# A change to a kernel

A Trainium2 kernel in raw Bass. Each change is traced through the code before it is run; then its result is given, and at the end why.

## The inputs

The reference program's inputs, by name, type and shape:

~~~text
L0_attn_x: float32 [4, 2048, 256]
L0_attn_rkv_w: float32 [1536, 256]
L0_attn_out_w: float32 [256, 512]
L0_attn_time_decay: float32 [256]
L0_attn_time_first: float32 [256]
L0_attn_time_decay_rev: float32 [256]
L0_attn_time_first_rev: float32 [256]
L0_ffn_gate_w: float32 [32, 256]
L0_ffn_gate_b: float32 [32]
L0_ffn_w1: float32 [32, 257, 1024]
L0_ffn_w2: float32 [32, 1025, 256]
L1_attn_wq: float32 [256, 256]
L1_attn_wk: float32 [256, 256]
L1_attn_wv: float32 [256, 256]
L1_ffn_router_prob: float32 [4, 512, 4]
L1_ffn_norm_w: float32 [256]
L1_ffn_norm_b: float32 [256]
L1_ffn_q_w: float32 [256, 256]
L1_ffn_q_b: float32 [256]
L1_ffn_k_w: float32 [256, 256]
L1_ffn_k_b: float32 [256]
L1_ffn_v_w: float32 [256, 256]
L1_ffn_v_b: float32 [256]
L1_ffn_o_w: float32 [256, 256]
L1_ffn_o_b: float32 [256]
~~~

## The kernel

This version passes the check below. Parts that the changes do not touch are left out, as marked.

~~~python
from contextlib import ExitStack
import concourse.bass as bass
from concourse import mybir
F32 = mybir.dt.float32
F32R = mybir.dt.float32r
ALU = mybir.AluOpType
ACT = mybir.ActivationFunctionType
AX_X = mybir.AxisListType.X
P = 128
B, T, D = 4, 2048, 256
TOK = B * T
GT = 512
J = GT // P
NG = TOK // GT
CC = D // P
EPS = 1e-5
def wait(eng, sem, value, step=None):
    if isinstance(value, int):
        if value > 0:
            eng.wait_ge(sem, value)
        return
    eng.wait_ge(sem, value)
    if step is not None:
        eng.sem_inc(step, 1)
def peeled(eng, n, body, last=False):
    body(0)
    end = n - 1 if last else n
    if end > 1:
        with eng.Fori(1, end) as i:
            body(i)
    if last:
        body(n - 1)
# ... lines 33 to 37 left out
    def __init__(self, eng, sem, per_round, step=None):
        self.eng, self.sem, self.per, self.step = eng, sem, per_round, step
# ... lines 40 to 48 left out
    def link(self, ins, apart=False):
# ... lines 50 to 53 left out
class Mem:
# ... lines 55 to 60 left out
    def sb(self, name, shape, dt=F32):
        return self.ctx.enter_context(self.nc.sbuf_tensor(f"{self.tag}_{name}", shape, dt))
    def ps(self, name, shape, dt=F32):
        return self.ctx.enter_context(self.nc.psum_tensor(f"{self.tag}_{name}", shape, dt))
    def sem(self, name):
        self.sems.append(self.nc.alloc_semaphore(name=f"{self.tag}_{name}"))
        return self.sems[-1]
def group(v, g):
    if isinstance(g, int):
        return v[g]
    n = len(v.shape)
    axes = " ".join("abcdef"[:n - 1])
    return v[bass.ds(g, 1)].rearrange(f"o {axes} -> (o a) {' '.join('abcdef'[1:n - 1])}")
# ... lines 74 to 78 left out
        ins = nc.vector.bn_stats(stats[:, j, :], src[:, j, :])
    ch.link(ins, apart=True)
    for j in range(J):
        ins = nc.vector.bn_aggr(mv[:, j, :], stats[:, j, :])
# ... lines 83 to 88 left out
        ins = nc.vector.tensor_scalar(dst[:, j, :], src[:, j, :], mv[:, j, 0:1], rstd[:, j:j + 1],
                                      ALU.subtract, ALU.mult)
    return ins
def phase_norm_x(nc, x_v, ident_d, xnT_d):
    with ExitStack() as ctx:
# ... lines 94 to 96 left out
        XT = [m.sb(f"XT{u}", [P, CC, GT]) for u in range(2)]
# ... lines 98 to 102 left out
        ident = m.sb("ident", [P, P])
        PT = [m.ps(f"PT{u}", [P, CC, GT]) for u in range(2)]
        loaded = [m.sem(f"loaded{u}") for u in range(2)]
        stored = [m.sem(f"stored{u}") for u in range(2)]
        const_ld, half_set, var_ready, rstd_ready, xn_ready = (m.sem(n) for n in (
            "const_ld", "half_set", "var_ready", "rstd_ready", "xn_ready"))
        turned, evac, dve_chain, pool_chain, dve_step, pool_step = (m.sem(n) for n in (
# ... lines 110 to 112 left out
        R = NG // 2
# ... lines 114 to 116 left out
            def body(i):
                for u in range(2):
                    wait(sp, xn_ready, 2 * i + u - 1)
                    sp.dma_start(X[u][:, :, :], group(x_v, 2 * i + u)).then_inc(loaded[u], 16)
# ... lines 121 to 124 left out
            def body(i):
                ch.start(i)
                for u in range(2):
                    g = 2 * i + u
                    wait(dve, loaded[u], 16 * i + 16)
                    ln_stats(nc, ch, X[u], stats, mv, var_ready)
                    wait(dve, rstd_ready, g + 1)
                    wait(dve, turned, g - 1)
                    ln_apply(nc, X[u], mv, rstd, XN[u]).then_inc(xn_ready, 1)
# ... lines 134 to 139 left out
            def body(i):
                ch.start(i)
                for u in range(2):
                    g = 2 * i + u
                    wait(pool, xn_ready, g)
                    wait(pool, var_ready, g + 1, pool_step)
                    ln_rstd(nc, ch, mv, veps, rstd, nhalf, rstd_ready)
# ... lines 147 to 150 left out
            def body(i):
                for u in range(2):
                    g = 2 * i + u
                    wait(pe, xn_ready, g + 1)
                    wait(pe, evac, g - 1)
                    for c in range(CC):
                        for j in range(J):
                            ins = nc.tensor.transpose(PT[u][:, c, j * P:(j + 1) * P],
                                                      XN[u][:, j, c * P:(c + 1) * P], ident[:, :])
                    ins.then_inc(turned, 1)
# ... lines 161 to 163 left out
            def body(i):
                for u in range(2):
                    g = 2 * i + u
                    wait(act, turned, g + 1)
                    wait(act, stored[u], 16 * i)
                    nc.scalar.activation(XT[u][:, :, :], PT[u][:, :, :], ACT.Copy).then_inc(evac, 1)
                    wait(act, evac, g + 1)
                    act.dma_start(group(out_v, g), XT[u][:, :, :]).then_inc(stored[u], 16)
# ... lines 172 to 174 left out
def phase_attention(nc, tag, H, DH, scale, qk_d, v_d, out_d, ident_d):
    N = B * H
    NBLK = T // P
    W = 512
    NCH = T // W
    NQ = 3 * DH
# ... lines 181 to 239 left out
    with ExitStack() as ctx:
# ... lines 241 to 250 left out
        ident = m.sb("ident", [P, P])
# ... lines 252 to 265 left out
        const_ld, preset, ring_put, ring_got, nm_ready, nmr_split, nmr_ready, mrow = (m.sem(n) for n in (
# ... lines 267 to 289 left out
        def _(sp):
            sp.dma_start(ident[:, :], ident_d).then_inc(const_ld, 16)
            sp.wait_ge(preset, NBUF)
            def load(it, s):
# ... lines 294 to 304 left out
            def m_row(it, s):
                wait(sp, nmr_ready, it + 1, sp_step)
                for h in HALVES:
                    for a in range(2):
                        row = h + NQ + a
                        sp.dma_start(QT[s % NBUF][row:row + 1, :].bitcast(F32),
                                     NMR[:, a, :].bitcast(F32)).then_inc(mrow, 16)
            def store(it, s, seq):
                if TWO:
                    wait(sp, ring_got, seq + 1, sp_step)
                    sp.dma_start(group(out_d, it), O[s % 2][:, :, :]).then_inc(ostored[s % 2], 16)
                    return
                wait(sp, norm_done, it + 1, sp_step)
                for c in range(NCH):
                    sp.dma_start(group(out_d, it)[:, c * W:(c + 1) * W],
                                 O[s % 2][c * DH:(c + 1) * DH, :]).then_inc(ostored[s % 2], 16)
# ... lines 321 to 335 left out
        def _(pool):
# ... lines 337 to 344 left out
            def m_parts(it, seq):
# ... lines 346 to 349 left out
                nc.gpsimd.tensor_tensor(NMR[:, 1, :], NMF[:, :], NMR[:, 0, :].bitcast(F32),
                                        ALU.subtract).then_inc(nmr_ready, 1)
            def add(it, s, i):
# ... lines 353 to 355 left out
                nc.gpsimd.tensor_tensor(SUM[i % 2][:, :, :], PB[:, a:a + NCH, :],
                                        PB[:, b:b + NCH, :], ALU.add).then_inc(sum_done, 1)
# ... lines 358 to 372 left out
        def _(pe):
            pe.wait_ge(const_ld, 16)
# ... lines 375 to 386 left out
            def max_turn(it, seq, r):
                wait(pe, nm_ready, it + 1)
                wait(pe, ring_got, seq - RING + 1, pe_step)
                nc.tensor.transpose(MX[r][0:NBLK, 0, 0:P], NM[:, :], ident[:, :]).then_inc(ring_put, 1)
# ... lines 391 to 407 left out
            def sums(it, s, i):
                if i == 0:
                    wait(pe, ls_ready, it)
                wait(pe, sum_done, PAIRS * it + i + 1)
                for c in range(NCH):
                    ins = nc.tensor.matmul(L[c * VW:(c + 1) * VW, :], ONES[:, :], SUM[i % 2][:, c, :],
                                           start=(i == 0), stop=(i == PAIRS - 1))
                ins.then_inc(l_done, 1)
# ... lines 416 to 427 left out
            def outputs(n, s, t):
                for kb in range(NBLK):
                    if value_step(kb) == t:
                        values(n, s, kb)
                for i in range(0 if TWO else PAIRS):
                    if sum_step(i) == t:
                        sums(n, s, i)
# ... lines 435 to 452 left out
        def _(act):
            def exps(it, s, t):
# ... lines 455 to 459 left out
                nc.scalar.activation(PB[:, t % NPB, :], SP_[(NSB * s + t) % NSR][:, :],
                                     ACT.Exp, scale=scale).then_inc(exp_done, 1)
            def put_values(it, s):
# ... lines 463 to 465 left out
                nc.scalar.activation(AVS[s % 2][:, :], AV[:, :], ACT.Copy).then_inc(avs_ready, 1)
            def put_sums(it):
                wait(act, rec_done, NCH * it)
                wait(act, l_done, PAIRS * (it + 1))
                nc.scalar.activation(LS[:, :], L[:, :], ACT.Copy).then_inc(ls_ready, 1)
# ... lines 471 to 483 left out
        def _(dve):
# ... lines 485 to 498 left out
            def normalise_turned(it, s, seq, r):
# ... lines 500 to 502 left out
                nc.vector.reciprocal(REC[s % 2][:, :, :], FO[:, :, :, DH]).then_inc(rec_done, 1)
                wait(dve, rec_done, it + 1)
                wait(dve, ostored[s % 2], 8 * NSTORE * it - 8 * NSTORE * (s % 2))
                nc.vector.tensor_tensor(out, FO[:, :, :, 0:DH],
                                        REC[s % 2][:, :, :].to_broadcast([P, W // P, NCH, DH]),
                                        ALU.mult).then_inc(ring_got, 1)
            def invert(it, s, q):
# ... lines 510 to 512 left out
                part = slice(q * W // NCH, (q + 1) * W // NCH)
                nc.vector.reciprocal(REC[s % 2][:, part], LS[:, part]).then_inc(rec_done, 1)
            def normalise(it, s):
# ... lines 516 to 518 left out
                nc.vector.tensor_tensor(O[s % 2][:, :], AVS[s % 2][:, :], REC[s % 2][:, :],
                                        ALU.mult).then_inc(norm_done, 1)
# ... lines 521 to 525 left out
            def outputs(n, s, t):
                for q in range(NCH):
                    if sum_step(PAIRS - 1) + 3 + 2 * q == t:
                        invert(n, s, q)
                if sum_step(PAIRS - 1) + 3 + 2 * NCH == t:
                    normalise(n, s)
            def window(n, s):
                for t in range(NSB):
                    tile = tile_at(t)
                    if tile and later(n, tile[0]):
                        maxima(n + tile[0], tile[1], *place(n, s, "max", tile))
                    if not TWO:
                        for unit in running(n, s, t):
                            outputs(*unit)
                    if TWO and t == OUT_STEP and (not isinstance(n, int) or n > 0):
                        normalise_turned(n - 1, s + NBUF - 1, *place(n, s, "out"))
                    if t == TURN_AT and later(n, 1):
                        take_turned(n + 1, *place(n, s, "turn"))
            rounds(dve, window)
            if TWO:
                normalise_turned(N - 1, N - 1, TAIL, TAIL % RING)
# ... lines 547 to 576 stand in the diff
        ROW = {0: 1, 1: 2, 2: 0}
        def span(dr, c):
# ... lines 579 to 733 stand in the diff
def phase_rows(nc, tag, src_kind, src, x_d, xnew_d, ident_d, post_kind, post, xn_d=None):
    E4 = T // GT
    NL = 3 if post_kind == "sliced" else 2
    H, DH = (HEADS1, DH1) if post_kind == "rope" else (HEADS2, DH2)
    with ExitStack() as ctx:
        m = Mem(nc, ctx, tag)
        X = [m.sb(f"X{u}", [P, J, D]) for u in range(2)]
        XN = [m.sb(f"XN{u}", [P, J, D]) for u in range(2)]
        TMP = m.sb("TMP", [P, J, D])
        XT = [m.sb(f"XT{u}", [P, CC, GT]) for u in range(2)]
        stats, mv, veps, rstd = ([m.sb(f"{q}{k}", [P, J] + e) for k in range(NL)]
                                 for q, e in (("stats", [6]), ("mv", [2]), ("veps", []), ("rstd", [])))
        nhalf = m.sb("nhalf", [P, J])
        ident = m.sb("ident", [P, P])
        PT = m.ps("PT", [P, CC, GT])
        if src_kind != "heads":
            PA = m.ps("PA", [P, J, D])
# ... lines 751 to 753 left out
        elif src_kind == "experts":
# ... lines 755 to 758 left out
        if post_kind == "gate":
# ... lines 760 to 762 left out
            PG = m.ps("PG", [EXPERTS, GT])
# ... lines 764 to 769 left out
        if post_kind == "rope":
# ... lines 771 to 776 left out
            PQ = m.ps("PQ", [P, GT])
        if post_kind == "sliced":
            XI = [m.sb(f"XI{u}", [P, J, D]) for u in range(2)]
            NW = m.sb("NW", [P, 2, D])
            BC = m.sb("BC", [P, 2, CC])
# ... lines 782 to 787 left out
        (const_ld, half_set, vb_set, a_done, var, rs, xnew, xn_ready, xi_ready, turned, xt,
         proj, vproj, post_done, v_done, chain, pool_chain, ro, qk_put, qk_got, hi_done,
         split_done, step, pstep, sstep, pe_step) = (m.sem(n) for n in names)
        a_ld, x_ld, x_st, n_st, l_st = ([m.sem(f"{n}{u}") for u in range(2)]
# ... lines 792 to 800 left out
        def before(b, e, k=1):
# ... lines 802 to 807 left out
        def _(sp):
            def const(dst, ap):
                sp.dma_start(dst, ap).then_inc(const_ld, 16)
# ... lines 811 to 826 left out
            def load(b, e):
# ... lines 828 to 833 left out
                elif src_kind == "experts":
                    wb = group(src[0], b)
                    sp.dma_start(A[u][:, :], wb[:, e * GT:(e + 1) * GT]).then_inc(a_ld[u], 16)
                    sp.dma_start(A2[u][:, :], group(src[1], b)).then_inc(a_ld[u], 16)
# ... lines 838 to 842 left out
                sp.dma_start(X[u][:, :, :], group(tokens(x_d), g)).then_inc(x_ld[u], 16)
            def store(b, e):
                g, u = E4 * b + e, e % 2
                wait(sp, xnew, g + 1, sstep)
                sp.dma_start(group(tokens(xnew_d), g), X[u][:, :, :]).then_inc(x_st[u], 16)
                if xn_d is not None:
                    wait(sp, xn_ready, g + 1, sstep)
                    sp.dma_start(group(tokens(xn_d), g), XN[u][:, :, :]).then_inc(n_st[u], 16)
# ... lines 851 to 867 left out
            def body(b):
                for e in range(E4):
                    load(b, e)
                    if before(b, e):
                        store(*before(b, e))
                        if before(b, e, LAG):
                            store_post(*before(b, e, LAG))
# ... lines 875 to 884 left out
        def _(pool):
# ... lines 886 to 895 left out
            def ln_scale(b, e, k):
                r = NL * (E4 * b + e) + k
                wait(pool, var, r + 1, pstep)
                nc.gpsimd.tensor_scalar(veps[k][:, :], mv[k][:, :, 1], EPS, None,
                                        ALU.add).then_inc(pool_chain, 1)
# ... lines 901 to 903 left out
            def split(b, e, ks):
                g, u = E4 * b + e, e % 2
                for k in ks:
# ... lines 907 to 911 left out
                    nc.gpsimd.tensor_tensor(LO[u][:, k, :], QF[k % 2][:, :], HI[u][:, k, :].bitcast(F32),
                                            ALU.subtract).then_inc(split_done, 1)
            def body(b):
                for e in range(E4):
                    turned_qk = before(b, e, 2) if post_kind == "rope" else None
                    ln_scale(b, e, 0)
                    if turned_qk:
                        split(*turned_qk, range(0, 2))
                    for k in range(1, NL):
                        ln_scale(b, e, k)
                    if turned_qk:
                        split(*turned_qk, range(2, 4))
# ... lines 924 to 928 left out
        def _(pe):
            pe.wait_ge(const_ld, 16 * NCONST)
# ... lines 931 to 955 left out
            def project(b, e):
                g, u = E4 * b + e, e % 2
                wait(pe, xt, g + 1)
                if post_kind == "gate":
# ... lines 960 to 963 left out
                    ins.then_inc(proj, 1)
                    return
                if post_kind == "rope":
                    for j in range(J):
# ... lines 968 to 972 left out
                        ins.then_inc(proj, 1)
# ... lines 974 to 1010 left out
            def body(b):
                for e in range(E4):
                    if e == 0 and isinstance(b, int) and b == 0:
                        source(b, e)
                    if before(b, e):
                        project(*before(b, e))
                    if following(b, e, E4):
                        source(*following(b, e, E4))
                    turn(b, e)
# ... lines 1020 to 1025 left out
        def _(act):
# ... lines 1027 to 1035 left out
            def post_act(b, e):
# ... lines 1037 to 1043 left out
                if post_kind == "sliced":
                    wait(act, l_st[u], stored_by(b, e))
                    for a in range(2):
                        wait(act, proj, 2 * g + a + 1)
                        for c in range(CC):
                            nc.scalar.activation(HI[u][:, 2 * a + c, :], PO[a][:, c, :], ACT.Identity,
                                                 bias=BC[:, a, c:c + 1]).then_inc(hi_done, 1)
# ... lines 1051 to 1065 left out
            def body(b):
                for e in range(E4):
                    if before(b, e):
                        post_act(*before(b, e))
                    copy_turned(b, e)
# ... lines 1071 to 1178 left out
def phase_experts(nc, lg_d, xn_d, w1_d, w2_d, pick_d, ident_d, w_d, o_d):
# ... lines 1180 to 1184 left out
    with ExitStack() as ctx:
# ... lines 1186 to 1202 left out
        OS = m.sb("OS", [P, EG, D])
        ident = m.sb("ident", [P, P])
# ... lines 1205 to 1214 left out
        w1_ld, w2_ld, x_ld = ([m.sem(f"{n}{u}") for u in range(2)] for n in ("w1_ld", "w2_ld", "x_ld"))
# ... lines 1216 to 1219 left out
        def part(v, eg, k):
# ... lines 1221 to 1224 left out
        def _(sp):
# ... lines 1226 to 1231 left out
            def load(eg, u):
                wait(sp, h_put, eg - 1, sp_step)
                for k in range(4):
                    sp.dma_start(W1[u][:, k, :, :], part(w1_v, eg, k)).then_inc(w1_ld[u], 16)
                wait(sp, o_put, eg - 1, sp_step)
                for k in range(4):
                    sp.dma_start(W2[u][:, k, :, :], part(w2_v, eg, k)).then_inc(w2_ld[u], 16)
            for eg in range(2):
                load(eg, eg)
            for b in range(2, B):
                sp.wait_ge(xb_used, b - 1)
                sp.dma_start(XB[b % 2][:, :, :], xb_v[b]).then_inc(x_ld[b % 2], 16)
# ... lines 1244 to 1255 left out
        def _(dve):
# ... lines 1257 to 1260 left out
            nc.vector.reciprocal(rtotal[:, :], total[:, :]).then_inc(soft, 1)
            dve.wait_ge(soft, 1)
            nc.vector.tensor_scalar(LG[:, :], LG[:, :], rtotal[:, 0:1], None, ALU.mult).then_inc(soft, 1)
# ... lines 1264 to 1268 left out
            nc.vector.tensor_tensor(LG[:, :], LG[:, :], RP[:, :], ALU.subtract).then_inc(w_done, 1)
# ... lines 1270 to 1277 left out
            dve.wait_ge(const_ld, 64)
            def round_(eg):
# ... lines 1280 to 1290 left out
                for k in range(4):
                    dst = OS[32 * k:32 * k + B, eg, :] if isinstance(eg, int) else \
                        OS[32 * k:32 * k + B, bass.ds(eg, 1), :].rearrange("p a d -> p (a d)")
                    nc.vector.tensor_copy(dst, PO[32 * k:32 * k + B, 0:D]).then_inc(o_got, 1)
# ... lines 1295 to 1309 left out
        def _(pe):
            pe.wait_ge(const_ld, 64)
# ... lines 1312 to 1320 left out
            for b in range(B):
                pe.wait_ge(x_ld[b % 2], 16 * (b // 2 + 1))
# ... lines 1323 to 1354 left out
            def body(i):
                for u in range(2):
                    round_(2 * i + u, u, i)
            peeled(pe, EG // 2, body)
def phase_out(nc, ao_d, ow_d, ob_d, xl_d, x_d, out_d):
    E4 = T // GT
    with ExitStack() as ctx:
# ... lines 1362 to 1374 left out
        (const_ld, half_set, a_done, summed, chain, var, rs, xnew,
         pool_chain, step, pstep, sstep, pe_step) = (m.sem(n) for n in names)
        a_ld, x_ld, z_ld, x_st = ([m.sem(f"{n}{u}") for u in range(2)] for n in ("a_ld", "x_ld", "z_ld", "x_st"))
# ... lines 1378 to 1381 left out
        def _(sp):
            for dst, ap in ((OW[:, :, :], ow_d.rearrange("(c p) n -> p c n", p=P)),
                            (OB[:, :], ob_d.partition_broadcast(P))):
                sp.dma_start(dst, ap).then_inc(const_ld, 16)
            def load(b, e):
                g, u = E4 * b + e, e % 2
                ab = group(ao_d.rearrange("(b c h) d t -> b (h d) c t", b=B, c=CC), b)
                wait(sp, a_done, g - 1, sstep)
                sp.dma_start(AT[u][:, :, :], ab[:, :, e * GT:(e + 1) * GT]).then_inc(a_ld[u], 16)
                wait(sp, xnew, g - 1, sstep)
                sp.dma_start(Z[u][:, :, :], group(tokens(xl_d), g)).then_inc(z_ld[u], 16)
                wait(sp, x_st[u], nth(b, e) - 16, sstep)
                sp.dma_start(X[u][:, :, :], group(tokens(x_d), g)).then_inc(x_ld[u], 16)
            def body(b):
                for e in range(E4):
                    load(b, e)
# ... lines 1398 to 1401 left out
        def _(pe):
            pe.wait_ge(const_ld, 32)
            def body(b):
                for e in range(E4):
                    g, u, mm = E4 * b + e, e % 2, D >> e
                    chunks = [(c, min(P, mm - c * P)) for c in range(CC) if mm > c * P]
                    wait(pe, a_ld[u], nth(b, e), pe_step)
                    wait(pe, summed, g, pe_step)
                    for j in range(J):
                        for c, k in chunks:
                            ins = nc.tensor.matmul(PA[:, j, 0:mm], AT[u][0:k, c, j * P:(j + 1) * P], OW[0:k, c, 0:mm],
                                                   start=(c == 0), stop=(c == len(chunks) - 1))
                    ins.then_inc(a_done, 1)
            peeled(pe, B, body)
        @block.scalar
        def _(act):
            def body(b):
                for e in range(E4):
                    g, u = E4 * b + e, e % 2
                    if e > 0 or not isinstance(b, int) or b > 0:
                        store(g - 1, 1 - u)
            def store(g, u):
                wait(act, xnew, g + 1)
                act.dma_start(group(tokens(out_d), g), X[u][:, :, :]).then_inc(x_st[u], 16)
# ... lines 1426 to 1428 left out
        def _(pool):
            nc.gpsimd.memset(nhalf[:, :], -0.5).then_inc(half_set, 1)
            pool.wait_ge(half_set, 1)
            def body(b):
                for e in range(E4):
                    g = E4 * b + e
                    wait(pool, var, g + 1, pstep)
                    nc.gpsimd.tensor_scalar(veps[:, :], mv[:, :, 1], EPS, None, ALU.add).then_inc(pool_chain, 1)
                    wait(pool, pool_chain, g + 1)
                    nc.gpsimd.tensor_tensor(rstd[:, :], veps[:, :], nhalf[:, :], ALU.pow).then_inc(rs, 1)
            peeled(pool, B, body)
        @block.vector
        def _(dve):
            ch = Chain(dve, chain, 3 * E4, step)
            dve.wait_ge(const_ld, 32)
            def body(b):
                ch.start(b)
                for e in range(E4):
                    g, u, mm = E4 * b + e, e % 2, D >> e
                    wait(dve, z_ld[u], nth(b, e))
                    ch.link(nc.vector.tensor_tensor(Z[u][:, :, 0:mm], Z[u][:, :, 0:mm],
                                                    OB[:, 0:mm].unsqueeze(1).to_broadcast([P, J, mm]), ALU.add))
                    wait(dve, a_done, g + 1)
                    nc.vector.tensor_tensor(Z[u][:, :, 0:mm], Z[u][:, :, 0:mm], PA[:, :, 0:mm],
                                            ALU.add).then_inc(summed, 1)
                    wait(dve, summed, g + 1, step)
# ... lines 1455 to 1457 left out
                    wait(dve, x_ld[u], nth(b, e))
                    nc.vector.tensor_tensor(X[u][:, :, :], X[u][:, :, :], TMP[:, :, :], ALU.add).then_inc(xnew, 1)
                ch.end()
            peeled(dve, B, body)
def sandwich(nc, d, out_d):
    def dram(name, shape):
        return nc.dram_tensor(name, shape, F32, kind="Internal").ap()
    xnT = dram("xnT", [CC, P, TOK])
    ycat = dram("ycat", [2 * CC, P, TOK])
    x1, xn2, x2, x3, xl = (dram(n, [TOK, D]) for n in ("x1", "xn2", "x2", "x3", "xl"))
    logits, routed = (dram(n, [B, EXPERTS, T]) for n in ("logits", "routed"))
    expert_out = dram("expert_out", [B, EXPERTS, D])
    qk1 = dram("qk1", [2, 2, B * HEADS1, DH1, T])
    v1 = dram("v1", [B * HEADS1, P, T // P, 32])
    ao1 = dram("ao1", [B * HEADS1, P, T // P, DH1])
    qk2 = dram("qk2", [2, 2, B * HEADS2, DH2, T])
    v2 = dram("v2", [B * HEADS2, P, T // P, 32])
# ... lines 1475 to 1481 stand in the diff
    phase_rows(nc, "r4", "experts", (routed, expert_out), x1, x2, ident, "rope", (d["wqkv1"], d["rope"], qk1, v1))
    phase_attention(nc, "at1", HEADS1, DH1, 1.0, qk1, v1, ao1, ident)
    phase_rows(nc, "r6", "heads", (ao1,), x2, x3, ident,
               "sliced", (d["wqkv2"], d["bias2"], d["norm_w"], d["norm_b"], qk2, v2), xn_d=xl)
    phase_attention(nc, "at2", HEADS2, DH2, D ** -0.5, qk2, v2, ao2, ident)
    phase_out(nc, ao2, d["o_w"], d["o_b"], xl, x3, out_d)
def kernel(**inputs):
    import numpy as _np
    import concourse.bacc as _bacc
    from concourse.bass_utils import run_bass_kernel_spmd as _run
    a = {k: _np.asarray(v) for k, v in inputs.items()}
    def columns(name):
        return _np.stack([a[name], a[name + "_rev"]]).reshape(2 * CC, P).T
    def selector(dh):
        width = 32 if dh + 1 <= 32 else 64
        return (_np.arange(P)[:, None] % width == _np.arange(dh + 1)[None, :]).astype(_np.float32)
    freq = (1.0 / 10000.0 ** (_np.arange(0, DH1, 2, dtype=_np.float32) / DH1)).astype(_np.float32)
    angle = _np.outer(_np.arange(T, dtype=_np.float32), freq)
    rope = _np.stack([_np.cos(angle), _np.sin(angle)], 1)
    rope = _np.stack([rope * DH1 ** -0.5, rope], 2).reshape(T // P, P, 2, 2, DH1 // 2)
    arrays = {
        "x": a["L0_attn_x"].reshape(TOK, D),
        "rkv_w": a["L0_attn_rkv_w"].T,
        "decay": columns("L0_attn_time_decay"),
        "first": columns("L0_attn_time_first"),
        "out_w": a["L0_attn_out_w"].T,
        "gate_w": a["L0_ffn_gate_w"].T,
# ... lines 1509 to 1511 left out
        "wqkv1": _np.concatenate([a["L1_attn_wq"].T, a["L1_attn_wk"].T, a["L1_attn_wv"].T], 1),
        "wqkv2": _np.concatenate([a["L1_ffn_q_w"].T, a["L1_ffn_k_w"].T, a["L1_ffn_v_w"].T], 1),
# ... lines 1514 to 1531 left out
    result = _run(nc, [feed], core_ids=[0]).results[0]["out_0"]
    return result.reshape(B, T, D)
~~~

## The check

Each version is built for the chip and then run in the instruction-level simulator with its race detector on. The run must end, and the outputs must be finite and agree with the reference within bounds. A version can fail by a data race, a semaphore race, a deadlock, NaN or inf, wrong values, a read of memory that it has not written, or a refusal by the build. The simulator fills memory that was never written with NaN and refuses most reads of bytes that still belong to an earlier tile.

## Change 1, to the kernel above

~~~diff
--- before.py
+++ after.py
@@ -547,30 +547,30 @@
             else:
                 for t in range(NSB, 2 * NSB):
                     outputs(N - 1, N - 1, t)
-def phase_wkv(nc, xnT_d, wT_d, decay_d, first_d, ycat_d):
+def phase_wkv(nc, xnT_d, wT_d, decay_d, first_d, ident_d, ycat_d):
     TC = 1024
     UNITS = [(dr, h, c) for dr in range(2) for h in range(CC) for c in range(T // TC)]
     NU = len(UNITS)
+    R_MAX = 2.0 ** 50
     with ExitStack() as ctx:
         m = Mem(nc, ctx, "wkv")
+        def pair(name, width=TC):
+            return [m.sb(f"{name}{u}", [P, width]) for u in range(2)]
         WT = m.sb("WT", [P, CC, 6 * D])
-        XT = m.sb("XT", [P, CC, T])
-        K, V, R = ([m.sb(f"{q}{u}", [P, TC]) for u in range(4)] for q in "KVR")
-        MN, NUM, DEN = ([m.sb(f"{q}{u}", [P, TC + 1]) for u in range(2)] for q in ("MN", "NUM", "DEN"))
-        E1S, E2S, E1, E2, EV, T2, Y = ([m.sb(f"{q}{u}", [P, TC]) for u in range(2)]
-                                       for q in ("E1S", "E2S", "E1", "E2", "EV", "T2", "Y"))
-        T1 = m.sb("T1", [P, TC])
-        T3 = m.sb("T3", [P, TC])
-        decay = m.sb("decay", [P, 2 * CC])
-        w = m.sb("w", [P, 2 * CC])
-        u_ = m.sb("u", [P, 2 * CC])
+        XT = [m.sb(f"XT{u}", [P, CC, T]) for u in range(2)]
+        V, ER, DL, E1S, E2S, E1, E2, EV, T2, T1, PD, G, Y = (pair(q) for q in (
+            "V", "ER", "DL", "E1S", "E2S", "E1", "E2", "EV", "T2", "T1", "PD", "G", "Y"))
+        MN, NUM, DEN = (pair(q, TC + 1) for q in ("MN", "NUM", "DEN"))
+        decay, w, u_, nc_ = (m.sb(q, [P, 2 * CC]) for q in ("decay", "w", "u", "nc"))
+        ident = m.sb("ident", [P, P])
         PQ = [m.ps(f"PQ{q}", [P, TC]) for q in range(3)]
-        const_ld, x_ld, w_exp, w_ready, proj, evac, mscan, dd = (m.sem(n) for n in (
-            "const_ld", "x_ld", "w_exp", "w_ready", "proj", "evac", "mscan", "dd"))
-        pd, relu, ex, pv, beta, chain, stored0, stored1, step = (m.sem(n) for n in (
-            "pd", "relu", "ex", "pv", "beta", "chain", "stored0", "stored1", "step"))
-        stored = [stored0, stored1]
-        mrec = m.sem("recip")
+        NP = m.ps("NP", [P, TC])
+        const_ld, w_exp, w_ready, proj, v_got, r_got, mscan, dd, relu, ex = (m.sem(n) for n in (
+            "const_ld", "w_exp", "w_ready", "proj", "v_got", "r_got", "mscan", "dd", "relu", "ex"))
+        pv, carry, num_done, den_done, t1_done, t3_done, d_done, er_min, p_done, n_put, lnd, g_done, y_done = (
+            m.sem(n) for n in ("pv", "carry", "num_done", "den_done", "t1_done", "t3_done", "d_done", "er_min",
+                               "p_done", "n_put", "lnd", "g_done", "y_done"))
+        stored, x_ld = ([m.sem(f"{q}{u}") for u in range(2)] for q in ("stored", "x_ld"))
         x_v = xnT_d.rearrange("c p (b t) -> b p c t", t=T)
         y_v = ycat_d.rearrange("q p (b t) -> b q p t", t=T)
         block = ctx.enter_context(nc.Block())
@@ -579,155 +579,212 @@
             return c * TC if dr == 0 else T - (c + 1) * TC
         def timed(ap, dr):
             return ap if dr == 0 else ap[:, ::-1]
+        def back(b, n, k):
+            if n >= k:
+                return b, n - k
+            return None if isinstance(b, int) and b == 0 else (b - 1, NU + n - k)
+        def after(b, n, k):
+            if n + k < NU:
+                return b, n + k
+            return None if isinstance(b, int) and b == B - 1 else (b + 1, n + k - NU)
         @block.sync
         def _(sp):
             sp.dma_start(WT[:, :, :], wT_d.rearrange("(c p) m -> p c m", p=P)).then_inc(const_ld, 16)
             sp.dma_start(decay[:, :], decay_d).then_inc(const_ld, 16)
             sp.dma_start(u_[:, :], first_d).then_inc(const_ld, 16)
+            sp.dma_start(ident[:, :], ident_d).then_inc(const_ld, 16)
+            def load(b):
+                sp.dma_start(XT[b % 2][:, :, :], x_v[b]).then_inc(x_ld[b % 2], 16)
             def store(b, n):
                 dr, h, c = UNITS[n]
-                yb = group(y_v, b)
-                wait(sp, beta, NU * b + n + 1)
-                sp.dma_start(yb[dr * CC + h, :, span(dr, c):span(dr, c) + TC],
+                wait(sp, y_done, NU * b + n + 1)
+                sp.dma_start(y_v[b][dr * CC + h, :, span(dr, c):span(dr, c) + TC],
                              Y[n % 2][:, :]).then_inc(stored[n % 2], 16)
-            def body(b):
-                wait(sp, proj, 3 * NU * b)
-                sp.dma_start(XT[:, :, :], group(x_v, b)).then_inc(x_ld, 16)
-                if not isinstance(b, int) or b > 0:
-                    store(b - 1, NU - 1)
-                for n in range(NU - 1):
+            load(0)
+            for b in range(B):
+                for n in range(NU):
+                    if n == 0 and b + 1 < B:
+                        wait(sp, proj, 3 * NU * b)
+                        load(b + 1)
                     store(b, n)
-            peeled(sp, B, body)
-            store(B - 1, NU - 1)
             for s in stored:
                 sp.wait_ge(s, 16 * B * NU // 2)
         @block.tensor
         def _(pe):
-            pe.wait_ge(const_ld, 48)
-            def body(b):
-                wait(pe, x_ld, 16 * b + 16)
-                for n, (dr, h, c) in enumerate(UNITS):
-                    g = NU * b + n
-                    for q in range(3):
-                        row = (dr * 3 + ROW[q]) * D + h * P
-                        wait(pe, evac, 3 * g + q - 2)
-                        for tt in range(TC // 512):
-                            t0 = span(dr, c) + tt * 512
-                            for cc in range(CC):
-                                ins = nc.tensor.matmul(PQ[q][:, tt * 512:(tt + 1) * 512],
-                                                       WT[:, cc, row:row + P], XT[:, cc, t0:t0 + 512],
-                                                       start=(cc == 0), stop=(cc == CC - 1))
-                        ins.then_inc(proj, 1)
-            peeled(pe, B, body)
+            pe.wait_ge(const_ld, 64)
+            def project(b, n):
+                dr, h, c = UNITS[n]
+                g = NU * b + n
+                if n == 0:
+                    wait(pe, x_ld[b % 2], 16 * (b // 2 + 1))
+                for q, free in enumerate((dd, v_got, r_got)):
+                    row = (dr * 3 + ROW[q]) * D + h * P
+                    wait(pe, free, g)
+                    for tt in range(TC // 512):
+                        t0 = span(dr, c) + tt * 512
+                        for cc in range(CC):
+                            ins = nc.tensor.matmul(PQ[q][:, tt * 512:(tt + 1) * 512],
+                                                   WT[:, cc, row:row + P], XT[b % 2][:, cc, t0:t0 + 512],
+                                                   start=(cc == 0), stop=(cc == CC - 1))
+                    ins.then_inc(proj, 1)
+            def numerator(b, n):
+                g, s = NU * b + n, n % 2
+                wait(pe, y_done, g)
+                wait(pe, pv, 2 * g + 2)
+                wait(pe, t1_done, g + 1)
+                for tt in range(TC // 512):
+                    t = slice(tt * 512, (tt + 1) * 512)
+                    for k, part in enumerate((T2, T1)):
+                        ins = nc.tensor.matmul(NP[:, t], ident[:, :], part[s][:, t], start=(k == 0), stop=(k == 1))
+                ins.then_inc(n_put, 1)
+            project(0, 0)
+            for b in range(B):
+                for n in range(NU):
+                    if after(b, n, 1):
+                        project(*after(b, n, 1))
+                    if back(b, n, 1):
+                        numerator(*back(b, n, 1))
+            numerator(B - 1, NU - 1)
         @block.scalar
         def _(act):
-            act.wait_ge(const_ld, 48)
+            act.wait_ge(const_ld, 64)
+            nc.scalar.preload_act_table_set("natural_log_exp_and_others")
             nc.scalar.activation(w[:, :], decay[:, :], ACT.Exp).then_inc(w_exp, 1)
-            act.wait_ge(w_ready, 1)
-            def body(b):
-                for n, (dr, h, c) in enumerate(UNITS):
-                    g = NU * b + n
-                    s = n % 2
-                    wait(act, beta, g - 3)
-                    for q, (dst, f) in enumerate(((K, ACT.Copy), (V, ACT.Copy), (R, ACT.Sigmoid))):
-                        wait(act, proj, 3 * g + q + 1)
-                        nc.scalar.activation(timed(dst[n % 4][:, :], dr), PQ[q][:, :], f).then_inc(evac, 1)
-                    j = dr * CC + h
-                    wait(act, dd, g + 1)
-                    wait(act, pd, 3 * g + 3)
-                    nc.scalar.activation(E1S[s][:, :], E1S[s][:, :], ACT.Exp, bias=w[:, j:j + 1]).then_inc(ex, 1)
-                    nc.scalar.activation(E2S[s][:, :], E2S[s][:, :], ACT.Exp).then_inc(ex, 1)
-                    nc.scalar.activation(E1[s][:, :], E1[s][:, :], ACT.Relu).then_inc(relu, 1)
-                    nc.scalar.activation(E2[s][:, :], E2[s][:, :], ACT.Exp).then_inc(ex, 1)
-                    wait(act, relu, g + 1)
-                    nc.scalar.activation(E1[s][:, :], E1[s][:, :], ACT.Exp, scale=-1.0).then_inc(ex, 1)
-            peeled(act, B, body)
+            act.wait_ge(w_ready, 2)
+            def weights(b, n):
+                dr, h, c = UNITS[n]
+                g, s, j = NU * b + n, n % 2, dr * CC + h
+                wait(act, pv, 2 * (g - 1))
+                wait(act, proj, 3 * g + 2)
+                nc.scalar.activation(timed(V[s][:, :], dr), PQ[1][:, :], ACT.Copy).then_inc(v_got, 1)
+                wait(act, p_done, g - 1)
+                wait(act, proj, 3 * g + 3)
+                nc.scalar.activation(timed(ER[s][:, :], dr), PQ[2][:, :], ACT.Exp, scale=-1.0).then_inc(r_got, 1)
+                wait(act, dd, g + 1)
+                nc.scalar.activation(E1S[s][:, :], DL[s][:, :], ACT.Relu).then_inc(relu, 1)
+                nc.scalar.activation(E2S[s][:, :], DL[s][:, :], ACT.Relu, scale=-1.0).then_inc(relu, 1)
+                nc.scalar.activation(E2[s][:, :], DL[s][:, :], ACT.Relu, bias=nc_[:, j:j + 1],
+                                     scale=-1.0).then_inc(relu, 1)
+                wait(act, relu, 3 * g + 1)
+                nc.scalar.activation(E1S[s][:, :], E1S[s][:, :], ACT.Exp, scale=-1.0).then_inc(ex, 1)
+                wait(act, relu, 3 * g + 2)
+                nc.scalar.activation(E2S[s][:, :], E2S[s][:, :], ACT.Exp, scale=-1.0).then_inc(ex, 1)
+                wait(act, relu, 3 * g + 3)
+                nc.scalar.activation(E2[s][:, :], E2[s][:, :], ACT.Exp, scale=-1.0).then_inc(ex, 1)
+                nc.scalar.activation(E1[s][:, :], DL[s][:, :], ACT.Exp, bias=nc_[:, j:j + 1],
+                                     scale=-1.0).then_inc(ex, 1)
+            def gain(b, n):
+                g, s = NU * b + n, n % 2
+                wait(act, p_done, g + 1)
+                nc.scalar.activation(PD[s][:, :], PD[s][:, :], ACT.Ln).then_inc(lnd, 1)
+                wait(act, y_done, g - 1)
+                wait(act, lnd, g + 1)
+                nc.scalar.activation(G[s][:, :], PD[s][:, :], ACT.Exp, scale=-1.0).then_inc(g_done, 1)
+            for b in range(B):
+                for n in range(NU):
+                    weights(b, n)
+                    if back(b, n, 1):
+                        gain(*back(b, n, 1))
+            gain(B - 1, NU - 1)
         @block.gpsimd
         def _(pool):
-            def body(b):
-                for n, (dr, h, c) in enumerate(UNITS):
-                    g = NU * b + n
-                    s = n % 2
-                    wait(pool, beta, g - 1)
-                    wait(pool, mscan, g + 1)
-                    nc.gpsimd.tensor_tensor(E1S[s][:, :], MN[s][:, 0:TC], MN[s][:, 1:TC + 1],
-                                            ALU.subtract).then_inc(pd, 1)
-                    nc.gpsimd.tensor_tensor(E2S[s][:, :], K[n % 4][:, :], MN[s][:, 1:TC + 1],
-                                            ALU.subtract).then_inc(pd, 1)
-                    wait(pool, dd, g + 1, step)
-                    nc.gpsimd.tensor_scalar(E2[s][:, :], E1[s][:, :], 0.0, None, ALU.min).then_inc(pd, 1)
-                    wait(pool, ex, 4 * g + 2)
-                    nc.gpsimd.tensor_tensor(EV[s][:, :], E2S[s][:, :], V[n % 4][:, :],
-                                            ALU.mult).then_inc(pv, 1)
-                    wait(pool, ex, 4 * g + 3)
-                    nc.gpsimd.tensor_tensor(T2[s][:, :], E2[s][:, :], V[n % 4][:, :],
-                                            ALU.mult).then_inc(pv, 1)
-            peeled(pool, B, body)
+            for g in range(B * NU):
+                s = g % 2
+                wait(pool, p_done, g - 1)
+                wait(pool, v_got, g + 1)
+                wait(pool, ex, 4 * g + 2)
+                nc.gpsimd.tensor_tensor(EV[s][:, :], E2S[s][:, :], V[s][:, :], ALU.mult).then_inc(pv, 1)
+                wait(pool, n_put, g - 1)
+                wait(pool, ex, 4 * g + 3)
+                nc.gpsimd.tensor_tensor(T2[s][:, :], E2[s][:, :], V[s][:, :], ALU.mult).then_inc(pv, 1)
         @block.vector
         def _(dve):
+            dve.wait_ge(const_ld, 64)
             dve.wait_ge(w_exp, 1)
             nc.vector.tensor_scalar(w[:, :], w[:, :], -1.0, None, ALU.mult).then_inc(w_ready, 1)
             dve.wait_ge(w_ready, 1)
-            LINKS = 10
+            nc.vector.scalar_tensor_tensor(out=nc_[:, :], in0=w[:, :], scalar=-1.0, in1=u_[:, :], op0=ALU.mult,
+                                           op1=ALU.subtract).then_inc(w_ready, 1)
+            def state(tile, g, n, init):
+                if UNITS[n][2] == 0:
+                    return nc.vector.memset(tile[g % 2][:, 0:1], init)
+                return nc.vector.tensor_copy(tile[g % 2][:, 0:1], tile[1 - g % 2][:, TC:TC + 1])
+            def carry_sums(b, n):
+                g = NU * b + n
+                wait(dve, num_done, g)
+                wait(dve, den_done, g)
+                state(NUM, g, n, 0.0).then_inc(carry, 1)
+                state(DEN, g, n, 0.0).then_inc(carry, 1)
             def alpha(b, n):
                 dr, h, c = UNITS[n]
                 j, s, g = dr * CC + h, n % 2, NU * b + n
-                base = 0 if isinstance(b, int) and g == 0 else LINKS * g - 9
-                if c == 0:
-                    nc.vector.memset(MN[s][:, 0:1], -1e38).then_inc(chain, 1)
-                else:
-                    nc.vector.tensor_copy(MN[s][:, 0:1], MN[1 - s][:, TC:TC + 1]).then_inc(chain, 1)
-                wait(dve, evac, 3 * g + 1)
-                wait(dve, chain, base + 1)
+                state(MN, g, n, -1e38).then_inc(carry, 1)
+                wait(dve, proj, 3 * g + 1)
+                wait(dve, carry, max(3 * g - 1, 1))
                 nc.vector.tensor_tensor_scan(MN[s][:, 1:TC + 1], w[:, j:j + 1].to_broadcast([P, TC]),
-                                             K[n % 4][:, :], MN[s][:, 0:1], ALU.add, ALU.max).then_inc(mscan, 1)
+                                             timed(PQ[0][:, :], dr), MN[s][:, 0:1], ALU.add,
+                                             ALU.max).then_inc(mscan, 1)
+                if back(b, n, 1):
+                    carry_sums(*back(b, n, 1))
+                wait(dve, ex, 4 * (g - 1))
                 wait(dve, mscan, g + 1)
-                nc.vector.scalar_tensor_tensor(out=E1[s][:, :], in0=K[n % 4][:, :], scalar=u_[:, j:j + 1],
-                                               in1=MN[s][:, 0:TC], op0=ALU.add, op1=ALU.subtract).then_inc(dd, 1)
-            def outputs(b, n):
+                nc.vector.scalar_tensor_tensor(out=DL[s][:, :], in0=timed(PQ[0][:, :], dr), scalar=w[:, j:j + 1],
+                                               in1=MN[s][:, 0:TC], op0=ALU.subtract,
+                                               op1=ALU.subtract).then_inc(dd, 1)
+            def sums(b, n):
+                s, g = n % 2, NU * b + n
+                wait(dve, carry, min(3 * g + 4, 3 * B * NU))
+                wait(dve, pv, 2 * g + 1)
+                nc.vector.tensor_tensor_scan(NUM[s][:, 1:TC + 1], E1S[s][:, :], EV[s][:, :], NUM[s][:, 0:1],
+                                             ALU.mult, ALU.add).then_inc(num_done, 1)
+                wait(dve, ex, 4 * g + 4)
+                nc.vector.tensor_tensor_scan(DEN[s][:, 1:TC + 1], E1S[s][:, :], E2S[s][:, :], DEN[s][:, 0:1],
+                                             ALU.mult, ALU.add).then_inc(den_done, 1)
+                wait(dve, n_put, g - 1)
+                wait(dve, num_done, g + 1)
+                nc.vector.scalar_tensor_tensor(out=T1[s][:, :], in0=E1[s][:, :], scalar=1.0, in1=NUM[s][:, 0:TC],
+                                               op0=ALU.min, op1=ALU.mult).then_inc(t1_done, 1)
+                wait(dve, lnd, g - 1)
+                wait(dve, g_done, g - 1)
+                wait(dve, den_done, g + 1)
+                nc.vector.scalar_tensor_tensor(out=PD[s][:, :], in0=E1[s][:, :], scalar=1.0, in1=DEN[s][:, 0:TC],
+                                               op0=ALU.min, op1=ALU.mult).then_inc(t3_done, 1)
+            def limit(b, n):
+                s, g = n % 2, NU * b + n
+                wait(dve, r_got, g + 1)
+                nc.vector.tensor_scalar(ER[s][:, :], ER[s][:, :], R_MAX, None, ALU.min).then_inc(er_min, 1)
+            def denominator(b, n):
+                s, g = n % 2, NU * b + n
+                wait(dve, t3_done, g + 1)
+                nc.vector.tensor_tensor(PD[s][:, :], PD[s][:, :], E2[s][:, :], ALU.add).then_inc(d_done, 1)
+                wait(dve, er_min, g + 1)
+                wait(dve, d_done, g + 1)
+                nc.vector.scalar_tensor_tensor(out=PD[s][:, :], in0=ER[s][:, :], scalar=1.0, in1=PD[s][:, :],
+                                               op0=ALU.add, op1=ALU.mult).then_inc(p_done, 1)
+            def result(b, n):
                 dr, h, c = UNITS[n]
                 s, g = n % 2, NU * b + n
-                base = LINKS * g + 2 if not (isinstance(b, int) and g == NU * B - 1) else LINKS * g + 1
-                if c == 0:
-                    nc.vector.memset(NUM[s][:, 0:1], 0.0).then_inc(chain, 1)
-                    nc.vector.memset(DEN[s][:, 0:1], 0.0).then_inc(chain, 1)
-                else:
-                    nc.vector.tensor_copy(NUM[s][:, 0:1], NUM[1 - s][:, TC:TC + 1]).then_inc(chain, 1)
-                    nc.vector.tensor_copy(DEN[s][:, 0:1], DEN[1 - s][:, TC:TC + 1]).then_inc(chain, 1)
-                wait(dve, chain, base + 2)
-                wait(dve, pv, 2 * g + 1)
-                nc.vector.tensor_tensor_scan(NUM[s][:, 1:TC + 1], E1S[s][:, :], EV[s][:, :], NUM[s][:, 0:1],
-                                             ALU.mult, ALU.add).then_inc(chain, 1)
-                nc.vector.tensor_tensor_scan(DEN[s][:, 1:TC + 1], E1S[s][:, :], E2S[s][:, :], DEN[s][:, 0:1],
-                                             ALU.mult, ALU.add).then_inc(chain, 1)
-                wait(dve, ex, 4 * g + 4)
-                wait(dve, chain, base + 3)
-                nc.vector.tensor_tensor(T1[:, :], E1[s][:, :], NUM[s][:, 0:TC], ALU.mult).then_inc(chain, 1)
-                wait(dve, chain, base + 4)
-                nc.vector.tensor_tensor(T3[:, :], E1[s][:, :], DEN[s][:, 0:TC], ALU.mult).then_inc(chain, 1)
-                wait(dve, pv, 2 * g + 2)
-                wait(dve, chain, base + 5)
-                nc.vector.tensor_tensor(T1[:, :], T1[:, :], T2[s][:, :], ALU.add).then_inc(chain, 1)
-                wait(dve, chain, base + 6)
-                nc.vector.tensor_tensor(T3[:, :], T3[:, :], E2[s][:, :], ALU.add).then_inc(chain, 1)
-                wait(dve, chain, base + 7)
-                wait(dve, evac, 3 * g + 3)
-                nc.vector.tensor_tensor(T1[:, :], T1[:, :], R[n % 4][:, :], ALU.mult).then_inc(chain, 1)
-                wait(dve, chain, base + 8)
-                nc.vector.reciprocal(T3[:, :], T3[:, :]).then_inc(mrec, 1)
-                wait(dve, mrec, g + 1)
-                wait(dve, chain, base + 9)
+                wait(dve, n_put, g + 1)
+                wait(dve, g_done, g + 1)
                 wait(dve, stored[s], 8 * NU * b + 16 * (n // 2))
-                nc.vector.tensor_tensor(timed(Y[s][:, :], dr), T1[:, :], T3[:, :], ALU.mult).then_inc(beta, 1)
-            def body(b):
+                nc.vector.tensor_tensor(timed(Y[s][:, :], dr), NP[:, :], G[s][:, :], ALU.mult).then_inc(y_done, 1)
+            for b in range(B):
                 for n in range(NU):
                     alpha(b, n)
-                    if n > 0:
-                        outputs(b, n - 1)
-                    elif not isinstance(b, int) or b > 0:
-                        outputs(b - 1, NU - 1)
-            peeled(dve, B, body)
-            outputs(B - 1, NU - 1)
+                    if back(b, n, 1):
+                        sums(*back(b, n, 1))
+                        limit(*back(b, n, 1))
+                    if back(b, n, 2):
+                        result(*back(b, n, 2))
+                    if back(b, n, 1):
+                        denominator(*back(b, n, 1))
+            last = (B - 1, NU - 1)
+            carry_sums(*last)
+            sums(*last)
+            limit(*last)
+            result(B - 1, NU - 2)
+            denominator(*last)
+            result(*last)
 EXPERTS = 32
 HEADS1, DH1 = 16, 16
 HEADS2, DH2 = 8, 32
@@ -1475,7 +1532,7 @@
     ao2 = dram("ao2", [B * HEADS2, DH2, T])
     ident = d["ident"]
     phase_norm_x(nc, tokens(d["x"]), ident, xnT)
-    phase_wkv(nc, xnT, d["rkv_w"], d["decay"], d["first"], ycat)
+    phase_wkv(nc, xnT, d["rkv_w"], d["decay"], d["first"], ident, ycat)
     phase_rows(nc, "r2", "scan", (ycat, d["out_w"]), d["x"], x1, ident,
                "gate", (d["gate_w"], d["gate_b"], logits), xn_d=xn2)
     phase_experts(nc, logits, xn2, d["w1"], d["w2"], d["pick"], ident, routed, expert_out)
~~~

### Trace

1. Hunks, with TC = 1024, NU = 8 and g = 8b + n from 0 to 31.
- Allocation: `XT` doubled, `K` and `R` gone, 13 pairs, `nc_`, `ident`, PSUM `NP`, 27 semaphores.
- SP: `ident` load, double-buffered `load`, stores on `y_done`.
- PE: `project` freed by `dd`, `v_got`, `r_got`; new `numerator` into `NP`.
- ACT: table preload, `weights`, `gain`.
- Pool: only `EV` and `T2`.
- DVE: `nc_`, scans reading `PQ[0]`, six stages, `carry`.
- The call passes `ident`.

2. Space. SBUF per partition: `WT` 12288, `XT` 32768, pairs 26 × 4096 = 106496, `MN/NUM/DEN` 24600, `ident` 512, small 64. The sum is 176728 bytes, far under about 208 KiB. PSUM: three `PQ` and `NP` at two banks each make exactly 8.

3. Operands. The `MN` scan, the `DL` op and `Y = NP * G` each take one PSUM tensor input. The Trainium skill, "PSUM — Partial Sum Buffer", allows VectorE at most one. Pool touches SBUF only. Each matmul writes 512 fp32 columns, and `start=(k == 0)` opens each `NP` bank once. On a reversed PSUM read and on `preload_act_table_set`, the Trainium skill does not say; both stay open as builder risks.

4. SP. Four constant DMAs give 64, which PE, ACT and DVE await. Can `load(b+1)` overwrite a live `XT`? Its slot belongs to batch b−1, and `wait(sp, proj, 3 * NU * b)` is 24 at b=1, all 24 projections of batch 0. `x_ld` waits are 16, 16, 32, 32, one DMA in flight per semaphore. `stored[s]`: 64b + 16(n//2), four stores per slot per batch; g=31 waits 240, the end 256.

5. `carry` by hand. alpha(0) makes 1 and waits 1. alpha(1) makes 2 and waits 2; carry_sums(0) makes 3, 4; sums(0) waits 4. alpha(2) makes 5 and waits 5. alpha(16) makes 47 and waits 47. alpha(31) makes 92, carry_sums(30) 94, sums(30) waits 94. The tail makes 96, and `min(97, 96)` is 96. Every wait equals the count issued so far.

6. Deadlock? Per trip g: PE runs project(g+1), numerator(g−1); DVE runs alpha(g), sums(g−1), limit(g−1), result(g−2), denominator(g−1); ACT runs weights(g), gain(g−1).
- alpha(g) needs project(g) and weights(g−2).
- sums(g−1) needs pool(g−1)'s first product, weights(g−1), numerator(g−3), gain(g−3).
- result(g−2) needs numerator(g−2), which sits after project(g) and needs result(g−3), sums(g−2) and pool(g−2). It also needs gain(g−2), which needs denominator(g−2) from DVE trip g−1.
- weights(g) needs `p_done` ≥ g−1 and alpha(g); gain(g−1) needs the end of DVE trip g, which asks ACT only for trip g−1.
- pool(g) needs numerator(g−2), available in PE trip g−1.
- `load(b+1)` follows store(b−1, 7), whose result needs only batch b's projections.
- Tail: numerator(30) needs result(29), DVE trip 31; numerator(31) needs result(30), issued before `result(*last)`.
No edge points forward into a cycle.

7. PSUM banks. `PQ[0]` has DVE as its only reader. The `DL` op waits `mscan` g+1, so `dd` ≥ g covers both reads of unit g−1. `PQ[1]` and `PQ[2]` are read by ACT alone, behind `proj` 3g+2 and 3g+3, and freed by `v_got` and `r_got`. `NP` is written behind `y_done` ≥ g and read behind `n_put` ≥ g+1. Each bank has one user at a time.

8. SBUF slot reuse, unit g against g−2.
- `V`: `pv` 2(g−1).
- `ER`, `E2`, `E1S`, `E2S`, `EV`: `p_done` g−1, reached through `den_done`, `t3_done`, `d_done`, with `num_done` waited in sums; `pv` covers Pool's reads.
- `DL`: `ex` 4(g−1), and ACT waited all three `relu` before those exps.
- `T1`, `T2`: `n_put` g−1.
- `PD`: `lnd` and `g_done` g−1.
- `G`: `y_done` g−1.
- `E1`: is the read by the `T1` op finished? No wait names `t1_done` on this path. ACT writes `E1` behind `p_done` g−1 and `dd` g+1, raised by DVE instructions four and more places later. The same skill page calls the VectorE queue strict FIFO with increments on completion; the order rests on that.

9. Same-engine DVE hazards. The `MN` copy reads column 1024 of scan g−1, and alpha(g−1) waited `mscan` g. It overwrites column 0, read by the `DL` op of g−2: alpha(g−1) waited `proj` 3(g−1)+1, which followed `dd` ≥ g−1. carry_sums(g) waits `num_done` and `den_done` g. It overwrites `NUM[s][:, 0]`, read by the `T1` op of g−2; result(g−2) already waited `n_put` g−1, which implies `t1_done` g−1, also in the tail through result(29). For `DEN`, denominator(g−2) waited `t3_done`. These close.

10. First reads. `nc_` is written at `w_ready` 2, which ACT awaits; `u_` and `ident` sit behind `const_ld` 64. In-place exps wait `relu` 3g+1 to 3g+3. Pool waits `ex` 4g+2 for `E2S` and 4g+3 for `E2`, matching issue order. The `NUM` scan gets `E1S` through `pv` 2g+1; `E1` comes at `ex` 4g+4. At c=0 the memsets seed column 0, so nothing unwritten is read.

11. Values, with M the previous maximum. `DL` = k − w − M and `nc_` = −w − u.
- `E1S` = exp(−relu(DL)) = exp(M + w − max(M + w, k)), as before.
- `E2S` = exp(−relu(−DL)) = exp(k − max(M + w, k)).
- −DL + `nc_` = M − k − u, so `E2` = exp(min(k + u − M, 0)) and min(`E1`, 1) equals the old `E1`.
- `G` = 1 / (den · (1 + exp(−r))), the sigmoid over the denominator.
Reading `timed(PQ[0])` gives the same sequence as the old reversed write of `K`; `V`, `ER` and `Y` are reversed alike.

12. NaN or inf? At a sequence start M = −1e38, so `DL` ≈ 1e38, `E1S` = `E1` = 0 and `E2` = 1. `E1` is now unclamped before the `min` and overflows only if M − k − u exceeds about 88, unlikely for projections of normalised rows. The `Ln` input is positive, since either `E2` = 1 or min(`E1`, 1) = 1 with `DEN` > 0.

13. Weighing. No fault is certain on any schedule. The open points are builder acceptance from step 3, the `E1` order in step 8 and the overflow in step 12. The riskiest new access is DVE's read of `PQ[0]` against PE's next write, closed by `wait(pe, free, g)` on `dd`. The version is expected to pass.

Verdict before the run: it passes the check (chance of passing: 80 in 100).

### Result

The version produced NaN or inf.

~~~text
NonfiniteError: dt.float32@wkv_DL0_set:[[1024, 128], [1, 1024]]_acted has 63211 nonfinite elements, 48.226165771484375%
~~~

## Trying a fix

Step 12's overflow of the unclamped `E1`, dismissed as unlikely, fits the 63211 nonfinite results (48.2% of 128 × 1024) of an activation reading `wkv_DL0`. Arguments must be bounded before `Exp`, since the later `min` cannot help. `ER` has the same exposure and is mended too.

~~~diff
--- before.py
+++ after.py
@@ -562,8 +562,10 @@
             "V", "ER", "DL", "E1S", "E2S", "E1", "E2", "EV", "T2", "T1", "PD", "G", "Y"))
         MN, NUM, DEN = (pair(q, TC + 1) for q in ("MN", "NUM", "DEN"))
-        decay, w, u_, nc_ = (m.sb(q, [P, 2 * CC]) for q in ("decay", "w", "u", "nc"))
+        decay, w, u_, nc_, uw = (m.sb(q, [P, 2 * CC]) for q in ("decay", "w", "u", "nc", "uw"))
+        cap = m.sb("cap", [P, 1])
         ident = m.sb("ident", [P, P])
         PQ = [m.ps(f"PQ{q}", [P, TC]) for q in range(3)]
         NP = m.ps("NP", [P, TC])
+        r_cap = m.sem("r_cap")
         const_ld, w_exp, w_ready, proj, v_got, r_got, mscan, dd, relu, ex = (m.sem(n) for n in (
             "const_ld", "w_exp", "w_ready", "proj", "v_got", "r_got", "mscan", "dd", "relu", "ex"))
@@ -651,5 +653,5 @@
             nc.scalar.preload_act_table_set("natural_log_exp_and_others")
             nc.scalar.activation(w[:, :], decay[:, :], ACT.Exp).then_inc(w_exp, 1)
-            act.wait_ge(w_ready, 2)
+            act.wait_ge(w_ready, 4)
             def weights(b, n):
                 dr, h, c = UNITS[n]
@@ -660,5 +662,9 @@
                 wait(act, p_done, g - 1)
                 wait(act, proj, 3 * g + 3)
-                nc.scalar.activation(timed(ER[s][:, :], dr), PQ[2][:, :], ACT.Exp, scale=-1.0).then_inc(r_got, 1)
+                nc.scalar.activation(timed(ER[s][:, :], dr), PQ[2][:, :], ACT.Relu,
+                                     bias=cap[:, 0:1]).then_inc(r_cap, 1)
+                wait(act, r_cap, g + 1)
+                nc.scalar.activation(ER[s][:, :], ER[s][:, :], ACT.Exp, bias=cap[:, 0:1],
+                                     scale=-1.0).then_inc(r_got, 1)
                 wait(act, dd, g + 1)
                 nc.scalar.activation(E1S[s][:, :], DL[s][:, :], ACT.Relu).then_inc(relu, 1)
@@ -666,12 +672,13 @@
                 nc.scalar.activation(E2[s][:, :], DL[s][:, :], ACT.Relu, bias=nc_[:, j:j + 1],
                                      scale=-1.0).then_inc(relu, 1)
-                wait(act, relu, 3 * g + 1)
+                nc.scalar.activation(E1[s][:, :], DL[s][:, :], ACT.Relu, bias=uw[:, j:j + 1]).then_inc(relu, 1)
+                wait(act, relu, 4 * g + 1)
                 nc.scalar.activation(E1S[s][:, :], E1S[s][:, :], ACT.Exp, scale=-1.0).then_inc(ex, 1)
-                wait(act, relu, 3 * g + 2)
+                wait(act, relu, 4 * g + 2)
                 nc.scalar.activation(E2S[s][:, :], E2S[s][:, :], ACT.Exp, scale=-1.0).then_inc(ex, 1)
-                wait(act, relu, 3 * g + 3)
+                wait(act, relu, 4 * g + 3)
                 nc.scalar.activation(E2[s][:, :], E2[s][:, :], ACT.Exp, scale=-1.0).then_inc(ex, 1)
-                nc.scalar.activation(E1[s][:, :], DL[s][:, :], ACT.Exp, bias=nc_[:, j:j + 1],
-                                     scale=-1.0).then_inc(ex, 1)
+                wait(act, relu, 4 * g + 4)
+                nc.scalar.activation(E1[s][:, :], E1[s][:, :], ACT.Exp, scale=-1.0).then_inc(ex, 1)
             def gain(b, n):
                 g, s = NU * b + n, n % 2
@@ -706,4 +713,6 @@
             nc.vector.scalar_tensor_tensor(out=nc_[:, :], in0=w[:, :], scalar=-1.0, in1=u_[:, :], op0=ALU.mult,
                                            op1=ALU.subtract).then_inc(w_ready, 1)
+            nc.vector.tensor_tensor(uw[:, :], w[:, :], u_[:, :], ALU.add).then_inc(w_ready, 1)
+            nc.vector.memset(cap[:, :], 34.657359).then_inc(w_ready, 1)
             def state(tile, g, n, init):
                 if UNITS[n][2] == 0:
~~~

`E1` becomes exp(−relu(DL + w + u)), at most 1, and `ER` stops near 2^50 before its `min`. `relu` now counts four per unit, `w_ready` four in all; `ex` still counts four, so `DL` reuse keeps its wait. One semaphore and two small tiles are added. `PQ[2]` is freed after the second pass, without a new cycle. The remaining risk is a hidden numerical or ordering fault further on. Chance of passing: 72 in 100.

The patched version passed the check.

The run confirms that the build, the counts and the values hold in the patched version, which was not run on a chip. The patch cures the fault by bounding the exponent of `E1`. The need of the `ER` hunk is not proven. It gives up the one-pass `ER` and `E1`, with `PQ[2]` freed only after a second activation. Both `op0=ALU.min` on `E1` could now go.

## Why change 1 failed

The rule comes from the message: an activation's result must be finite when written, so a clamp in a later reader comes too late. The earlier kernel was protected by `ACT.Relu` on `E1` before `ACT.Exp, scale=-1.0`, which kept the argument at or below 0.

Likely only the checker objects to `E1`: both its readers apply `min` with 1.0, which turns +inf into 1. This is not run on a chip.

The trace in hindsight. Step 12 stood on the faulty line and dismissed it: "unlikely for projections of normalised rows". It assumed small k and u, though the scales of `rkv_w` and `first` are not printed; normalising x bounds neither. Step 13 then listed this as one of three open points and named another access the riskiest. Its "No fault is certain on any schedule" did not hold in the run: the overflow depends on the values and not on the schedule.

The diff gave two signs. It removes the `Relu` that kept this exponent at or below 0, and it adds `R_MAX = 2.0 ** 50`, which allows for projections below about −35. Step 11 proved equality only after the `min`, not finiteness before it.

Step 12 skipped another unclamped `Exp` that the change adds, into `ER`; the patched version bounds it as well. It keeps step 8's `E1` reuse with no wait on `t1_done`, where a `Relu` now makes the first write. Step 3's builder doubts fell when the version built. The recount confirms 27 semaphores, 176728 bytes and the `carry` values for the failing version.

To carry over. When a change adds an `Exp`, or moves a clamp from before one to after it, bound the exponent's argument from the code and the input scales that are printed. If it has no upper bound and the input scales are not printed, treat inf in the activation's own output as a live failure, since the checker objects before the later `min` runs.
